# A change to a kernel

A Trainium2 kernel in raw Bass. Each change is traced through the code before it is run; then its result is given, and at the end why.

## The inputs

From the reference program:

~~~python
kernel_name = 'mk_seq_postln_d1_jaxref_r4_dfec09'
_drawn_inputs = setup_inputs
def setup_inputs(seed: int=0):
    np.random.seed(seed)
    _w = jnp.asarray
    def _L0_attn_setup():
        import jax, jax.numpy as jnp
        import numpy as np
        B, T, C = (4, 512, 256)
        NUM_HEADS = 16
        OUT_DIM = 256
        HEAD_DIM = OUT_DIM // NUM_HEADS
        key = jax.random.key(seed)
        kx, kk, kq, kv, kp = jax.random.split(key, 5)
        return {'x': jax.random.normal(kx, (B, T, C), dtype=jnp.float32), 'W_key': jax.random.normal(kk, (OUT_DIM, C), dtype=jnp.float32), 'W_query': jax.random.normal(kq, (OUT_DIM, C), dtype=jnp.float32), 'W_value': jax.random.normal(kv, (OUT_DIM, C), dtype=jnp.float32), 'W_proj': jax.random.normal(kp, (OUT_DIM, OUT_DIM), dtype=jnp.float32)}
    _L0_attn_in = _L0_attn_setup()
    def _L0_ffn_setup():
        import jax, jax.numpy as jnp
        import numpy as np
        DIM = 256
        NUM_EXPERTS = 8
        HIDDEN = 1024
        CAP_FACTOR = 2.0
        B, S = (4, 512)
        key = jax.random.key(seed)
        ks = jax.random.split(key, 6)
        scale_r = 1.0 / np.sqrt(DIM)
        scale_1 = 1.0 / np.sqrt(DIM)
        scale_2 = 1.0 / np.sqrt(HIDDEN)
        return {'x': jax.random.normal(ks[0], (B, S, DIM), dtype=jnp.float32), 'router_w': jax.random.uniform(ks[1], (NUM_EXPERTS, DIM), jnp.float32, -scale_r, scale_r), 'w1': jax.random.uniform(ks[2], (NUM_EXPERTS, DIM, HIDDEN), jnp.float32, -scale_1, scale_1), 'b1': jax.random.uniform(ks[3], (NUM_EXPERTS, HIDDEN), jnp.float32, -scale_1, scale_1), 'w2': jax.random.uniform(ks[4], (NUM_EXPERTS, HIDDEN, DIM), jnp.float32, -scale_2, scale_2), 'b2': jax.random.uniform(ks[5], (NUM_EXPERTS, DIM), jnp.float32, -scale_2, scale_2)}
    _L0_ffn_in = _L0_ffn_setup()
    _d = {'L0_attn_x': _L0_attn_in['x'], 'L0_attn_W_key': _L0_attn_in['W_key'], 'L0_attn_W_query': _L0_attn_in['W_query'], 'L0_attn_W_value': _L0_attn_in['W_value'], 'L0_attn_W_proj': _L0_attn_in['W_proj'], 'L0_ffn_router_w': _L0_ffn_in['router_w'], 'L0_ffn_w1': _L0_ffn_in['w1'], 'L0_ffn_b1': _L0_ffn_in['b1'], 'L0_ffn_w2': _L0_ffn_in['w2'], 'L0_ffn_b2': _L0_ffn_in['b2']}
    _x0 = _d['L0_attn_x']
    _d['L0_attn_x'] = jax.random.normal(jax.random.fold_in(jax.random.key(seed), 1), (8, 512, 256), dtype=_x0.dtype)
    del _x0
    return _d
def setup_inputs(seed=0):
    import zlib
    import numpy as np
    out = dict(_drawn_inputs(seed))
    spreads = {}
    factors = {'L0_ffn_b1': 8.0, 'L0_ffn_b2': 8.0}
    for name, (base, spread) in spreads.items():
        noise = np.random.default_rng([zlib.crc32(name.encode()), seed]).standard_normal(out[name].shape)
        drawn = base * np.exp(spread * noise) if base else spread * noise
        out[name] = jnp.asarray(drawn.astype(out[name].dtype))
    for name, factor in factors.items():
        out[name] = (out[name] * factor).astype(out[name].dtype)
    return out
~~~

## The kernel

This version passes the check below. Parts that the changes do not touch are left out, as marked.

~~~python
import numpy as np
import concourse.bass as bass
from concourse import mybir
from contextlib import ExitStack
F32 = mybir.dt.float32
F32R = mybir.dt.float32r
BF16 = mybir.dt.bfloat16
I32 = mybir.dt.int32
U32 = mybir.dt.uint32
ALU = mybir.AluOpType
ACT = mybir.ActivationFunctionType
AX = mybir.AxisListType
P = 128
B, T, C = 8, 512, 256
H, D = 16, 16
E, HID = 8, 1024
CAP = int(T * 2.0 / E) + 1
KC = C // P
TT = T // P
KH = HID // P
PAIRS = H // 2
GROUPS = H // 4
VW = 32
BIG_NEG = -1.0e30
EPS = 1e-5
S_SCALE = float(C) ** -1 * float(D) ** -0.5
O_SCALE = float(C) ** -0.5 * float(C) ** -0.5
K_PARTS = (0, 0, 1, 1, 0, 2)
Q_PARTS = (0, 1, 0, 1, 2, 0)
BLOCKS = len(K_PARTS) + len(Q_PARTS)
KQ = len(K_PARTS) * D
KM = KQ + 3
ST_UNITS = (((0, 0, 0),), ((0, 1, 0), (0, 3, 384)), ((0, 2, 0), (1, 2, 256)), ((1, 0, 0),), ((1, 1, 0), (1, 3, 384)))
UP = len(ST_UNITS)
ST_AT = {(h, kb): (u, c) for u, unit in enumerate(ST_UNITS) for h, kb, c in unit}
N_UNITS = [(qb, h - heads + 1, heads) for h in range(H) for qb, heads in ((3, 1), (2, 1), (1, 2), (0, 4)) if (h + 1) % heads == 0]
NU = len(N_UNITS)
N_QUARTER = NU // 4
ST_RING, N_RING, PT_RING = 2, 3, 4
STAGES = (
# ... lines 41 to 74 left out
)
NAT_LEAD = 3
HH = H // 2
EARLY = 6
ROUNDS = -(-CAP // 8)
CUTS_AT = ((B, 1), (B, 12))
ROUND_AT = [(B - 1, place) for place in (1, 2, 8, 11, 12, 16, 17, 23, 25, 26, 32, 38, 39)]
ROUND_AT += [(B, place) for place in (1, 5, 12, 16)]
STARTED = [(-2, stage, n) for stage in ("qk", "v", "stack") for n in range(4)]
STARTED += [(-1, "stack", 0), (-1, "nmcut", 0), (-1, "nm", 0)]
AV_PLACES = (4, 5, 6, 7)
BY_ACT = ("qk", "v", "nm", "ot")
BY_DVE = ("onorm", "proj", "pick", "picked")
def steps():
    for i in range(-3, B + 1):
        for g in range(4):
            nat_b, nat_0 = (4 * i + g + NAT_LEAD) // 4, (4 * i + g + NAT_LEAD) % 4 * N_QUARTER
            for k in range(10):
                if (i, g, k) == (-1, 3, 0):
                    yield "nmcut", 0, 0
                    yield "nm", 0, 0
                if 0 <= i < B:
                    yield "st", i, (2 * g) * UP + k
                if 0 <= nat_b < B:
                    for n in range(N_QUARTER * k // 10, N_QUARTER * (k + 1) // 10):
                        yield "nat", nat_b, nat_0 + n
                group = i * GROUPS + g - 1
                if k in AV_PLACES and 0 <= group < B * GROUPS:
                    yield "av", group, AV_PLACES.index(k)
                if (i, g, k) == (-2, 0, 0):
                    for stage, n in (("qk", 0), ("qk", 1), ("stack", 0), ("centre", 0), ("qk", 2), ("qk", 3), ("v", 0), ("v", 1), ("v", 2), ("v", 3)):
                        yield stage, 0, n
                if (i, g, k) == (-1, 2, 0):
                    yield "fold", 0, 0
                for gg, kk, stage, ahead, n in STAGES:
                    if (gg, kk) == (g, k) and 0 <= i + ahead < B and (i, stage, n) not in STARTED:
                        yield stage, i + ahead, n
                        if (i, stage, n) == (-1, "qk", 1):
                            yield "stack", 1, 0
                place = 10 * g + k
                if (i, place) == (B - 1, 1):
                    yield "pick", 0, 0
                if (i, place) in ROUND_AT:
                    yield "round", 0, ROUND_AT.index((i, place))
                if (i, place) in CUTS_AT:
                    yield "cut", 0, CUTS_AT.index((i, place))
                if (i, place) == (B, 17):
                    yield "picked", 0, 0
                    yield "fetch", 0, 0
def numbers(stages):
    return {x: n for n, x in enumerate(x for x in steps() if x[0] in stages)}
def pick_round(nc, link, pool, best, at, r):
    src, eight = pool[r % 2], slice(8 * r, 8 * r + 8)
    link(nc.vector.max(best[:, eight], src[:, :]))
    link(nc.vector.max_index(at[:, eight], best[:, eight], src[:, :]))
    if r + 1 < ROUNDS:
        link(nc.vector.match_replace(pool[(r + 1) % 2][:, :], best[:, eight], src[:, :], -1.0))
def weight_parts(ahead, name, slot):
    m, n = (KC, HID) if name == "w1" else (KH, C)
    both = ahead[name][:, slot, :].bitcast(F32R).rearrange("p (i m n) -> p i m n", i=2, m=m)
    return both[:, 0, :, :], both[:, 1, :, :]
def attention(nc, ctx, xt_d, x_d, wqkv_d, wp_d, wpn_d, rw_d, x1_d, acc_d, ident, scores, chosen, w1_d, w2_d, ahead):
    def sb(name, shape, dt):
        return ctx.enter_context(nc.sbuf_tensor(name, shape, dt))
    def pb(name, shape, dt=F32):
        return ctx.enter_context(nc.psum_tensor(name, shape, dt))
    def sem(name):
        return ctx.enter_context(nc.semaphore(name))
# ... lines 143 to 173 left out
    half = sb("half", [P, TT], F32)
# ... lines 175 to 184 left out
    av_ps = pb("av_ps", [P, T])
    stage_ps = [pb(f"stage_ps{n}", [P, T]) for n in range(2)]
    early = EARLY * E
    row_pool = [sb(f"row_pool{n}", [early, T], F32) for n in range(2)]
    best = sb("best", [early, 8 * ROUNDS], F32)
    best_at = sb("best_at", [early, 8 * ROUNDS], U32)
    best_f = sb("best_f", [early, 8 * ROUNDS], F32)
    base_i = sb("base_i", [P, EARLY], I32)
    w_in = sem("w_in")
    wp_in = sem("wp_in")
# ... lines 195 to 203 left out
    dve_step = sem("dve_step")
# ... lines 205 to 223 left out
    dve_ready = sem("dve_ready")
    dve_free = sem("dve_free")
# ... lines 226 to 231 left out
    scored = sem("scored")
    best_ready = sem("best_ready")
    left_in = sem("left_in")
    bases = sem("bases")
    part_d = nc.dram_tensor("part_d", [2, 2, 3, 2, P, T], BF16).ap()
    act_no, dve_no = numbers(BY_ACT), numbers(BY_DVE)
    banked = [x for x in steps() if x[0] in BY_ACT + BY_DVE]
    turn_no = {x: n for n, x in enumerate(banked)}
    def is_first(stage, b):
        return stage in ("qk", "v") and b == 0
    def stage_bank(stage, b, n):
        return st_ps[act_no[(stage, b, n)] % ST_RING] if is_first(stage, b) else stage_ps[turn_no[(stage, b, n)] % 2]
    block = ctx.enter_context(nc.Block())
    @block.sync
    def _(sp):
        def load_xt(b):
            sp.dma_start(xt[:, :, :], xt_d[:, b * T:(b + 1) * T].rearrange("(k p) n -> p k n", p=P)).then_inc(xt_in, 16)
# ... lines 249 to 251 left out
        for stage, b, n in steps():
# ... lines 253 to 270 left out
            elif stage == "stack":
# ... lines 272 to 275 left out
                for which, stack, blocks in ((0, qst, Q_PARTS), (1, kst, K_PARTS)):
                    for at, part in enumerate(blocks):
                        src = part_d[which, b % 2, part, n, :, :].rearrange("(h d) n -> d h n", d=D)
                        sp.dma_start(stack[at * D:(at + 1) * D, b % 2, HH * n:HH * (n + 1), :], src).then_inc(stack_in[n][b % 2], 16)
                if (b, n) == (B - 1, 1):
                    sp.wait_ge(x_split, B)
                    sp.wait_ge(qk_rest, 4 * B)
                    sp.dma_start(ahead["w1_raw"][:, :, :], w1_d[0].rearrange("(k p) n -> p k n", p=P)).then_inc(ahead["w1_in"], 16)
                    sp.dma_start(ahead["w2_raw"][:, :, :], w2_d[0].rearrange("(k p) n -> p k n", p=P)).then_inc(ahead["w2_in"], 16)
            elif stage == "picked":
                sp.wait_ge(best_ready, 1)
                sp.dma_start(chosen["left_f"][0:EARLY, :], best_f[:, P:P + 1]).then_inc(left_in, 16)
                sp.dma_start(chosen["left_gate"][0:EARLY, :], best[:, P:P + 1]).then_inc(left_in, 16)
            elif stage == "x1" and n == TT - 1:
                sp.wait_ge(x1_ready, TT * (b + 1))
                for dst in (x1_d, acc_d):
                    sp.dma_start(dst[b * T:(b + 1) * T, :].rearrange("(t p) n -> p t n", p=P), res[:, b % 2, :, :]).then_inc(x1_out, 16)
        sp.wait_ge(x1_out, 32 * B)
        sp.wait_ge(left_in, 32)
        sp.wait_ge(ahead["w1_in"], 16)
        sp.wait_ge(ahead["w2_in"], 16)
    @block.gpsimd
    def _(pool):
        made = [0]
        def link(ins):
            made[0] += 1
            ins.then_inc(pool_step, 1)
            pool.wait_ge(pool_step, made[0])
        link(nc.gpsimd.memset(ident[:, :], 0.0))
        link(nc.gpsimd.affine_select(out=ident[:, :], in_=ident[:, :], compare_op=ALU.not_equal, fill=1.0, base=0,
                                     pattern=[[-1, P]], channel_multiplier=1))
        nc.gpsimd.tensor_copy(ident_b[:, :], ident[:, :]).then_inc(consts, 1)
        nc.gpsimd.memset(mean_of[:, :], 1.0 / C).then_inc(rw_mean, 1)
        link(nc.gpsimd.memset(tri[:, :, :], 0.0))
        nc.gpsimd.affine_select(out=tri[:, 3, :], in_=tri[:, 3, :], compare_op=ALU.is_ge, fill=BIG_NEG, base=0,
                                pattern=[[-1, P]], channel_multiplier=1).then_inc(consts, 1)
        link(nc.gpsimd.memset(half[:, :], -0.5))
        link(nc.gpsimd.memset(zero[:, :], 0.0))
        nc.gpsimd.iota(base_i[:, :], pattern=[[T, EARLY]], base=0, channel_multiplier=0).then_inc(bases, 1)
        for stage, b, n in steps():
            if stage == "st":
                pool.wait_ge(exp_done, (b * PAIRS * UP) + n + 1)
# ... lines 318 to 321 left out
                nc.gpsimd.affine_select(out=x, in_=x, compare_op=ALU.is_ge, fill=0.0, base=0,
                                        pattern=[[0, len(tiles)], [1, P]], channel_multiplier=-1).then_inc(masked, 1)
            elif stage == "qk" and b:
                tile = 4 * b + n
# ... lines 326 to 366 left out
        for stage, b, n in steps():
# ... lines 368 to 429 left out
    def _(dve):
        made = [0]
        def link(ins):
            made[0] += 1
            ins.then_inc(dve_step, 1)
            dve.wait_ge(dve_step, made[0])
# ... lines 436 to 439 left out
        for stage, b, n in steps():
# ... lines 441 to 493 left out
            elif stage == "proj":
# ... lines 495 to 503 left out
                if n == TT - 1:
# ... lines 505 to 508 left out
                    made[0] += TT
                    dve.wait_ge(dve_step, made[0])
                    nc.vector.tensor_scalar_add(ve[:, :], mv[:, :, 1], EPS).then_inc(var_ready, 1)
            elif stage == "logit":
                u = scores[:, :, b, :]
                dve.wait_ge(dve_free, dve_no[("proj", b, TT - 1)] + 1)
                dve.wait_ge(rstd_ready, b + 1)
                link(nc.vector.tensor_reduce(out=lmax[:, :], in_=u, axis=AX.X, op=ALU.max))
                if b >= 1:
                    dve.wait_ge(lexp, b)
                link(nc.vector.tensor_tensor(lg[:, :, :], u, lmax[:, :].unsqueeze(2).to_broadcast([P, TT, E]), ALU.subtract))
                nc.vector.tensor_tensor(lg[:, :, :], lg[:, :, :], rstd[:, :].unsqueeze(2).to_broadcast([P, TT, E]), ALU.mult).then_inc(lg_ready, 1)
            elif stage == "pick":
                nc.vector.tensor_copy(row_pool[0][:, :], ps[0:early, :]).then_inc(dve_free, 1)
                dve.wait_ge(dve_free, dve_no[(stage, b, n)] + 1)
            elif stage == "round":
                pick_round(nc, link, row_pool, best, best_at, n)
                if n == ROUNDS - 1:
                    nc.vector.tensor_copy(best_f[:, :], best_at[:, :]).then_inc(best_ready, 1)
            elif stage == "picked":
                dve.wait_ge(bases, 1)
                src = ps[:, 0:2 * early].rearrange("p (a b e) -> p a b e", a=2, b=EARLY)
                link(nc.vector.tensor_tensor(chosen["tok_no"][:, 0:EARLY, :], src[:, 0, :, :],
                                             base_i[:, :].unsqueeze(2).to_broadcast([P, EARLY, E]), ALU.add))
                nc.vector.tensor_copy(chosen["gate"][:, 0:EARLY, :], src[:, 1, :, :]).then_inc(dve_free, 1)
            elif stage == "score":
                dve.wait_ge(lexp, b + 1)
                link(nc.vector.tensor_reduce(out=lsum[:, :], in_=lge[:, :, :], axis=AX.X, op=ALU.add))
                link(nc.vector.reciprocal(linv[:, :], lsum[:, :]))
                nc.vector.tensor_tensor(scores[:, :, b, :], lge[:, :, :], linv[:, :].unsqueeze(2).to_broadcast([P, TT, E]), ALU.mult).then_inc(scored, 1)
    @block.tensor
    def _(pe):
        pe.wait_ge(w_split, 1)
        for stage, b, n in steps():
# ... lines 543 to 647 left out
            elif stage == "proj":
# ... lines 649 to 653 left out
                for k in range(KC):
                    ins = nc.tensor.matmul(ps[:, 0:C + E], o_t[:, k, toks], wp[:, k, :], start=k == 0, stop=k == KC - 1)
                ins.then_inc(dve_ready, 1)
            elif stage == "pick":
                pe.wait_ge(scored, EARLY)
                for t in range(TT):
                    ins = nc.tensor.transpose(ps[0:early, t * P:(t + 1) * P],
                                              scores[:, t, 0:EARLY, :].rearrange("p b e -> p (b e)"), ident[:, :])
                ins.then_inc(dve_ready, 1)
            elif stage == "picked":
                pe.wait_ge(best_ready, 1)
                nc.tensor.transpose(ps[:, 0:early], best_f[:, 0:P], ident[0:early, 0:early])
                nc.tensor.transpose(ps[:, early:2 * early], best[:, 0:P], ident[0:early, 0:early]).then_inc(dve_ready, 1)
LEFT = B
CHUNKS = ((0, 1, 2), (3, 4, 5), (6, 7, LEFT))
NC = len(CHUNKS)
LATE = B - EARLY
JOBS = [(0, 0), (0, 1), (1, 0), (1, 1), (0, 2), (1, 2)] + [(e, c) for e in range(2, E - 1) for c in range(NC)]
JOBS += [(E - 1, c) for c in (2, 0, 1)]
NQ = len(JOBS)
H_RING, Y_RING, TOK_RING, G_RING = 3, 2, 3, 3
TURN_AT, FETCH_AT = 6, 5
SECOND_AT = ((0, 3), (0, 4))
PIECES = 4
LO_BY_POOL = 2
PICKED_AT = (2, 3)
ROUNDS_IN = (5, 6, 6)
DOWN_AT = (2, 5, 8)
def rows_of(tile):
    return B if tile == LEFT else P
def job(q):
    e, c = JOBS[q]
    return e, CHUNKS[c], sum(rows_of(j) for j in CHUNKS[c])
FIRST_JOB = {e: min(q for q in range(NQ) if JOBS[q][0] == e) for e in range(E)}
LAST_JOB = {e: max(q for q in range(NQ) if JOBS[q][0] == e) for e in range(E)}
FINISH = [((NQ - 2, 0), "load", 6), ((NQ - 2, 1), "load", 7), ((NQ - 2, 4), "norm", 6), ((NQ - 2, 7), "norm", 7),
# ... lines 690 to 692 left out
FIN_NO = {b: n for n, b in enumerate(b for _, stage, b in FINISH if stage == "load")}
FIN_OWN = 4
def low_at(stage, e, piece):
    q, m = cut_at("cut1" if stage == "low1" else "cut2", e)
    m += (2 if stage == "low1" else 3 if e > 1 else 5) + piece
    return q + m // (KH + 2), m % (KH + 2)
# ... lines 699 to 708 left out
def expert_steps():
    rounds = 0
    yield "turn", 0, 0
    yield "rows", 0, 0
    for q in range(-1, NQ):
        for m in range(KH + 2):
            if q + 1 < NQ and m < KH:
                yield "up", q + 1, m
            for e in range(1, E):
                for stage in ("cut1", "cut2"):
                    if (q, m) == cut_at(stage, e):
                        yield stage, e, 0
            if q + 1 < len(ROUNDS_IN) and (m + 1) * ROUNDS_IN[q + 1] // (KH + 1) > m * ROUNDS_IN[q + 1] // (KH + 1):
                yield "round", 0, rounds
                rounds += 1
            for at, stage, b in FINISH:
                if (q, m) == at:
                    yield stage, b, 0
            if (q, m) == PICKED_AT:
                yield "picked", 0, 0
            if m == (1 if q < 0 else TURN_AT) and q + 2 < NQ:
                yield "turn", q + 2, 0
            if m == FETCH_AT and TOK_RING <= q + 3 < NQ:
                yield "fetch", q + 3, 0
            if q >= 0 and m in DOWN_AT:
                yield "down", q, m // 3
            for e in range(1, E):
                for stage in ("low1", "low2"):
                    for piece in range(PIECES):
                        if (q, m) == low_at(stage, e, piece):
                            yield stage, e, piece
def adds_before():
    out = {}
    for q, (e, c) in enumerate(JOBS):
        for j in CHUNKS[c]:
            out[q, j] = {}
            for x in range(B + 1) if j == LEFT else (j, LEFT):
                adders = [JOBS[qq][0] for qq in range(q) if x in CHUNKS[JOBS[qq][1]]]
                out[q, j][x] = max([n + 1 for n, adder in enumerate(adders) if adder != e], default=0)
    return out
ADDS = adds_before()
def experts(nc, ctx, x1_d, acc_d, w1_d, b1_d, w2_d, b2_d, out_d, ident, scores, chosen, ahead):
    def sb(name, shape, dt):
        return ctx.enter_context(nc.sbuf_tensor(name, shape, dt))
    def sem(name):
        return ctx.enter_context(nc.semaphore(name))
    late = LATE * E
    tok_no, gate, left_f, left_gate = (chosen[n] for n in ("tok_no", "gate", "left_f", "left_gate"))
    row_pool = [sb(f"late_pool{n}", [late, T], F32) for n in range(2)]
    best = sb("late_best", [late, 8 * ROUNDS], F32)
    best_at = sb("late_best_at", [late, 8 * ROUNDS], U32)
    best_f = sb("late_best_f", [late, 8 * ROUNDS], F32)
    base_i = sb("late_base_i", [P, LATE, E], I32)
    lbase_i = sb("lbase_i", [B, E], I32)
    left_no = sb("left_no", [B, E], U32)
# ... lines 764 to 786 left out
    h_ps = [ctx.enter_context(nc.psum_tensor(f"h_ps{n}", [P, T], F32)) for n in range(H_RING)]
    y_ps = [ctx.enter_context(nc.psum_tensor(f"y_ps{n}", [P, T], F32)) for n in range(Y_RING)]
    tp_ps = [ctx.enter_context(nc.psum_tensor(f"tp_ps{n}", [P, T], F32)) for n in range(KC)]
    pick_ps = ctx.enter_context(nc.psum_tensor("pick_ps", [P, T], F32))
    rows_ready = sem("rows_ready")
    rows_taken = sem("rows_taken")
    dve_step2 = sem("dve_step2")
    bases = sem("bases2")
    best_ready = sem("best_ready2")
    best_t = sem("best_t")
    left_in = sem("left_in2")
    picked = sem("picked")
    bias_in = sem("bias_in")
    w1_in, w2_in = ahead["w1_in"], ahead["w2_in"]
    w1_top, w2_top = ahead["w1_top"], ahead["w2_top"]
# ... lines 802 to 819 left out
    def _(sp):
        def load_w1(e):
            sp.wait_ge(w1_cut, PIECES * e)
            sp.dma_start(w1_raw[:, :, :], w1_d[e].rearrange("(k p) n -> p k n", p=P)).then_inc(w1_in, 16)
        def load_w2(e):
            sp.wait_ge(w2_cut, PIECES * e)
            sp.dma_start(w2_raw[:, :, :], w2_d[e].rearrange("(k p) n -> p k n", p=P)).then_inc(w2_in, 16)
        sp.dma_start(b1[:, :, :], b1_d.rearrange("p (e m) -> p e m", e=E)).then_inc(bias_in, 16)
        sp.dma_start(b2[:, :, :], b2_d.rearrange("e c -> (e c)").rearrange("(o n) -> o n", o=1).to_broadcast([P, E * C])).then_inc(bias_in, 16)
        load_w1(1)
        load_w2(1)
        for stage, q, n in expert_steps():
            if stage == "low1" and n == PIECES - 1 and q + 1 < E:
                load_w1(q + 1)
            elif stage == "low2" and n == PIECES - 1 and q + 1 < E:
                load_w2(q + 1)
            elif stage == "load":
                at = FIN_NO[q]
                sp.wait_ge(added[q], 16 * E)
                sp.wait_ge(added[LEFT], 16 * E)
                if at >= FIN_OWN:
                    sp.wait_ge(w1_cut, PIECES * E)
                    sp.wait_ge(w2_cut, PIECES * E)
                sp.dma_start(fin[at], acc_d[q * T:(q + 1) * T, :].rearrange("(t p) n -> p t n", p=P)).then_inc(fin_in[at], 16)
            elif stage == "picked":
                sp.wait_ge(best_ready, 1)
                sp.dma_start(left_f[EARLY:B, :], best_f[:, P:P + 1]).then_inc(left_in, 16)
                sp.dma_start(left_gate[EARLY:B, :], best[:, P:P + 1]).then_inc(left_in, 16)
        sp.wait_ge(fin_out, 16 * B)
    @block.gpsimd
    def _(pool):
        def choice(e, j):
            return left_no[:, e:e + 1] if j == LEFT else tok_no[:, j, e:e + 1]
        def gather(q):
            e, tiles, _ = job(q)
            if q >= TOK_RING:
                pool.wait_ge(tp_done, KC * (q - TOK_RING + 1))
            if LEFT in tiles:
                pool.wait_ge(picked, 2)
            for at, j in enumerate(tiles):
                nc.gpsimd.indirect_dma_start(tok[q % TOK_RING][0:rows_of(j), at, :], None, x1_d[:, :],
                                             bass.IndirectOffsetOnAxis(ap=choice(e, j), axis=0)).then_inc(tok_in[q % TOK_RING], 16)
        nc.gpsimd.iota(base_i[:, :, :], pattern=[[T, LATE], [0, E]], base=EARLY * T, channel_multiplier=0).then_inc(bases, 1)
        nc.gpsimd.iota(lbase_i[:, :], pattern=[[0, E]], base=0, channel_multiplier=T).then_inc(bases, 1)
        nc.gpsimd.memset(half2[:, :], -0.5).then_inc(bases, 1)
        gather(2)
        for stage, q, n in expert_steps():
# ... lines 867 to 894 left out
        for stage, q, n in expert_steps():
# ... lines 896 to 924 left out
        def store(b, at):
            act.wait_ge(fin_done, TT * (at + 1))
            act.dma_start(out_d[b * T:(b + 1) * T, :].rearrange("(t p) n -> p t n", p=P), fin[at]).then_inc(fin_out, 16)
        for b, at in FIN_NO.items():
# ... lines 929 to 937 left out
    def _(dve):
        made = [0]
        def link(ins):
            made[0] += 1
            ins.then_inc(dve_step2, 1)
            dve.wait_ge(dve_step2, made[0])
        for stage, q, n in expert_steps():
            if stage == "turn":
                _, _, cols = job(q)
                for k in range(KC):
                    dve.wait_ge(tp_hi, KC * q + k + 1)
                    nc.vector.tensor_tensor(tt_lo[:, q % TOK_RING, k, 0:cols], tp_ps[k][:, 0:cols],
                                            tt_hi[:, q % TOK_RING, k, 0:cols].bitcast(F32), ALU.subtract).then_inc(tp_lo, 1)
            elif stage == "round":
                if n == 0:
                    dve.wait_ge(rows_ready, 1)
                    nc.vector.tensor_copy(row_pool[0][:, :], pick_ps[0:late, :]).then_inc(rows_taken, 1)
                    dve.wait_ge(rows_taken, 1)
                pick_round(nc, link, row_pool, best, best_at, n)
                if n == ROUNDS - 1:
                    nc.vector.tensor_copy(best_f[:, :], best_at[:, :]).then_inc(best_ready, 1)
            elif stage == "picked":
                dve.wait_ge(best_t, 1)
                dve.wait_ge(bases, 3)
                src = pick_ps[:, 0:2 * late].rearrange("p (a b e) -> p a b e", a=2, b=LATE)
                link(nc.vector.tensor_copy(gate[:, EARLY:B, :], src[:, 1, :, :]))
                nc.vector.tensor_tensor(tok_no[:, EARLY:B, :], src[:, 0, :, :], base_i[:, :, :], ALU.add).then_inc(picked, 1)
                dve.wait_ge(left_in, 32)
                nc.vector.tensor_tensor(left_no[:, :], left_f[:, :], lbase_i[:, :], ALU.add).then_inc(picked, 1)
            elif stage in ("low1", "low2"):
                name, raw, hi, lo, top, done = (("w1", w1_raw, w1_hi, w1_lo, w1_top, w1_cut) if stage == "low1" else
                                                ("w2", w2_raw, w2_hi, w2_lo, w2_top, w2_cut))
                dve.wait_ge(top, q + 1)
                nc.vector.tensor_tensor(piece_of(lo[q % 2], name, n), piece_of(raw, name, n),
                                        piece_of(hi[q % 2], name, n).bitcast(F32), ALU.subtract).then_inc(done, 1)
            elif stage == "up" and q >= LO_BY_POOL:
                _, _, cols = job(q)
# ... lines 975 to 1007 left out
    def _(pe):
        for stage, q, n in expert_steps():
# ... lines 1010 to 1018 left out
                                                  ident[0:rows, 0:rows])
                    ins.then_inc(tp_done, 1)
            elif stage == "rows":
                for t in range(TT):
                    ins = nc.tensor.transpose(pick_ps[0:late, t * P:(t + 1) * P], scores[:, t, EARLY:B, :].rearrange("p b e -> p (b e)"),
                                              ident[:, :])
                ins.then_inc(rows_ready, 1)
            elif stage == "picked":
                pe.wait_ge(best_ready, 1)
                nc.tensor.transpose(pick_ps[:, 0:late], best_f[:, 0:P], ident[0:late, 0:late])
                nc.tensor.transpose(pick_ps[:, late:2 * late], best[:, 0:P], ident[0:late, 0:late]).then_inc(best_t, 1)
            elif stage == "up":
                at = KH * q + n
                if n == 0:
# ... lines 1033 to 1057 left out
def build(nc, xt_d, x_d, wqkv_d, wp_d, wpn_d, rw_d, w1_d, b1_d, w2_d, b2_d, out_d):
    x1_d = nc.dram_tensor("x1", [B * T, C], F32).ap()
    acc_d = nc.dram_tensor("acc", [B * T, C], F32).ap()
    with ExitStack() as both:
        def sb(name, shape, dt):
            return both.enter_context(nc.sbuf_tensor(name, shape, dt))
        ident = sb("ident", [P, P], F32)
        scores = sb("scores", [P, TT, B, E], F32)
        chosen = {
            "tok_no": sb("tok_no", [P, B, E], U32),
            "gate": sb("gate", [P, B, E], F32),
            "left_f": sb("left_f", [B, E], F32),
            "left_gate": sb("left_gate", [B, E], F32),
        }
        ahead = {
# ... lines 1073 to 1078 left out
            "w1_top": both.enter_context(nc.semaphore("w1_top")),
            "w2_top": both.enter_context(nc.semaphore("w2_top")),
            "w1_cut": both.enter_context(nc.semaphore("w1_cut")),
            "w2_cut": both.enter_context(nc.semaphore("w2_cut")),
            "w1_in": both.enter_context(nc.semaphore("w1_in")),
            "w2_in": both.enter_context(nc.semaphore("w2_in")),
            "tok_in0": both.enter_context(nc.semaphore("tok_in0")),
            "tok_in1": both.enter_context(nc.semaphore("tok_in1")),
        }
        with ExitStack() as ctx:
            attention(nc, ctx, xt_d, x_d, wqkv_d, wp_d, wpn_d, rw_d, x1_d, acc_d, ident, scores, chosen, w1_d, w2_d, ahead)
        with ExitStack() as ctx:
            experts(nc, ctx, x1_d, acc_d, w1_d, b1_d, w2_d, b2_d, out_d, ident, scores, chosen, ahead)
def kernel(L0_attn_x, L0_attn_W_key, L0_attn_W_query, L0_attn_W_value, L0_attn_W_proj,
           L0_ffn_router_w, L0_ffn_w1, L0_ffn_b1, L0_ffn_w2, L0_ffn_b2):
    import concourse.bacc as bacc
    from concourse.bass_utils import run_bass_kernel_spmd
    x = np.asarray(L0_attn_x).reshape(B * T, C)
    wqkv = np.concatenate([np.asarray(L0_attn_W_query).T, np.asarray(L0_attn_W_key).T, np.asarray(L0_attn_W_value).T], axis=1)
    arrays = {
        "in_xt": x.T,
        "in_x": x,
        "in_wqkv": wqkv,
        "in_wp": np.asarray(L0_attn_W_proj).T,
        "in_wpn": np.asarray(L0_attn_W_proj),
        "in_rw": np.asarray(L0_ffn_router_w).T,
        "in_w1": np.asarray(L0_ffn_w1),
        "in_b1": np.asarray(L0_ffn_b1).reshape(E, KH, P).transpose(2, 0, 1).reshape(P, E * KH),
        "in_w2": np.asarray(L0_ffn_w2),
        "in_b2": np.asarray(L0_ffn_b2),
    }
    arrays = {n: np.ascontiguousarray(a) for n, a in arrays.items()}
    nc = bacc.Bacc("TRN2", target_bir_lowering=False, num_devices=1)
    args = [nc.dram_tensor(n, a.shape, mybir.dt.from_np(a.dtype), kind="ExternalInput").ap() for n, a in arrays.items()]
    out = nc.dram_tensor("out_0", (B * T, C), F32, kind="ExternalOutput").ap()
    build(nc, *args, out)
    r = run_bass_kernel_spmd(nc, [arrays], core_ids=[0])
    return r.results[0]["out_0"].reshape(B, T, C)
~~~

## The check

Each version is built for the chip and then run in the instruction-level simulator with its race detector on. The run must end, and the outputs must be finite and agree with the reference within bounds. A version can fail by a data race, a semaphore race, a deadlock, NaN or inf, wrong values, a read of memory that it has not written, or a refusal by the build. The simulator fills memory that was never written with NaN and refuses most reads of bytes that still belong to an earlier tile.

## Change 1, to the kernel above

~~~diff
--- before.py
+++ after.py
@@ -75,11 +75,14 @@
 )
 NAT_LEAD = 3
 HH = H // 2
+HALF = T // 2
+B_AT = 64
 EARLY = 6
 ROUNDS = -(-CAP // 8)
-CUTS_AT = ((B, 1), (B, 12))
-ROUND_AT = [(B - 1, place) for place in (1, 2, 8, 11, 12, 16, 17, 23, 25, 26, 32, 38, 39)]
-ROUND_AT += [(B, place) for place in (1, 5, 12, 16)]
+CUTS_AT = ((B, 4), (B, 12))
+PICK_AT = ((B - 2, 33), (B - 2, 35), (B, 3))
+ROUND_AT = [(B - 2, place) for place in (37, 39)]
+ROUND_AT += [(B - 1, place) for place in (2, 8, 11, 12, 14, 16, 18, 20, 23, 25, 27, 29, 31, 34, 37)]
 STARTED = [(-2, stage, n) for stage in ("qk", "v", "stack") for n in range(4)]
 STARTED += [(-1, "stack", 0), (-1, "nmcut", 0), (-1, "nm", 0)]
 AV_PLACES = (4, 5, 6, 7)
@@ -112,14 +115,17 @@
                         if (i, stage, n) == (-1, "qk", 1):
                             yield "stack", 1, 0
                 place = 10 * g + k
-                if (i, place) == (B - 1, 1):
+                if (i, place) == PICK_AT[0]:
+                    yield "halved", 0, 0
+                if (i, place) == PICK_AT[1]:
                     yield "pick", 0, 0
                 if (i, place) in ROUND_AT:
                     yield "round", 0, ROUND_AT.index((i, place))
                 if (i, place) in CUTS_AT:
                     yield "cut", 0, CUTS_AT.index((i, place))
-                if (i, place) == (B, 17):
+                if (i, place) == PICK_AT[2]:
                     yield "picked", 0, 0
+                    yield "joined", 0, 0
                     yield "fetch", 0, 0
 def numbers(stages):
     return {x: n for n, x in enumerate(x for x in steps() if x[0] in stages)}
@@ -129,11 +135,27 @@
     link(nc.vector.max_index(at[:, eight], best[:, eight], src[:, :]))
     if r + 1 < ROUNDS:
         link(nc.vector.match_replace(pool[(r + 1) % 2][:, :], best[:, eight], src[:, :], -1.0))
+def take_halves(nc, halves, scores, seqs):
+    n = (seqs.stop - seqs.start) * E
+    for half in range(2):
+        yield nc.vector.tensor_copy(halves[:, :, half * B_AT:half * B_AT + n],
+                                    scores[:, 2 * half:2 * half + 2, seqs, :].rearrange("p t b e -> p t (b e)"))
+def put_halves(nc, ps, halves, n, ident):
+    for t in range(2):
+        ins = nc.tensor.transpose(ps[0:B_AT + n, t * P:(t + 1) * P], halves[:, t, 0:B_AT + n], ident[:, :])
+    return ins
+def turn_halves(nc, ps, best_f, best, n, ident):
+    b = slice(B_AT, B_AT + n)
+    for at, (rows, x) in enumerate(((slice(0, n), best_f), (slice(0, n), best), (b, best_f), (b, best))):
+        first, last = (0, P) if at < 2 else (1, 0)
+        nc.tensor.transpose(ps[:, at * n:(at + 1) * n], x[rows, first:first + P], ident[rows, rows])
+        ins = nc.tensor.transpose(ps[0:1, (4 + at) * n:(5 + at) * n], x[rows, last:last + 1], ident[rows, rows])
+    return ins
 def weight_parts(ahead, name, slot):
     m, n = (KC, HID) if name == "w1" else (KH, C)
     both = ahead[name][:, slot, :].bitcast(F32R).rearrange("p (i m n) -> p i m n", i=2, m=m)
     return both[:, 0, :, :], both[:, 1, :, :]
-def attention(nc, ctx, xt_d, x_d, wqkv_d, wp_d, wpn_d, rw_d, x1_d, acc_d, ident, scores, chosen, w1_d, w2_d, ahead):
+def attention(nc, ctx, xt_d, x_d, wqkv_d, wp_d, wpn_d, rw_d, x1_d, acc_d, ident, mirror, halves, scores, chosen, w1_d, w2_d, ahead):
     def sb(name, shape, dt):
         return ctx.enter_context(nc.sbuf_tensor(name, shape, dt))
     def pb(name, shape, dt=F32):
@@ -185,10 +207,18 @@
     av_ps = pb("av_ps", [P, T])
     stage_ps = [pb(f"stage_ps{n}", [P, T]) for n in range(2)]
     early = EARLY * E
-    row_pool = [sb(f"row_pool{n}", [early, T], F32) for n in range(2)]
-    best = sb("best", [early, 8 * ROUNDS], F32)
-    best_at = sb("best_at", [early, 8 * ROUNDS], U32)
-    best_f = sb("best_f", [early, 8 * ROUNDS], F32)
+    both_halves = B_AT + early
+    row_pool = [sb(f"row_pool{n}", [both_halves, HALF], F32) for n in range(2)]
+    best = sb("best", [both_halves, 8 * ROUNDS], F32)
+    best_at = sb("best_at", [both_halves, 8 * ROUNDS], U32)
+    best_f = sb("best_f", [both_halves, 8 * ROUNDS], F32)
+    sides = sb("sides", [P, 4 * early], F32)
+    ends = sb("ends", [1, 4 * early], F32)
+    first_side = sb("first_side", [P, early], F32)
+    no = sb("no", [P, early], F32)
+    end_gate = sb("end_gate", [1, early], F32)
+    end_side = sb("end_side", [1, early], F32)
+    end_no = sb("end_no", [1, early], F32)
     base_i = sb("base_i", [P, EARLY], I32)
     w_in = sem("w_in")
     wp_in = sem("wp_in")
@@ -232,6 +262,10 @@
     scored = sem("scored")
     best_ready = sem("best_ready")
     left_in = sem("left_in")
+    left_out = sem("left_out")
+    halved = sem("halved")
+    sides_in = sem("sides_in")
+    mirrored = sem("mirrored")
     bases = sem("bases")
     part_d = nc.dram_tensor("part_d", [2, 2, 3, 2, P, T], BF16).ap()
     act_no, dve_no = numbers(BY_ACT), numbers(BY_DVE)
@@ -283,9 +317,9 @@
                     sp.dma_start(ahead["w1_raw"][:, :, :], w1_d[0].rearrange("(k p) n -> p k n", p=P)).then_inc(ahead["w1_in"], 16)
                     sp.dma_start(ahead["w2_raw"][:, :, :], w2_d[0].rearrange("(k p) n -> p k n", p=P)).then_inc(ahead["w2_in"], 16)
             elif stage == "picked":
-                sp.wait_ge(best_ready, 1)
-                sp.dma_start(chosen["left_f"][0:EARLY, :], best_f[:, P:P + 1]).then_inc(left_in, 16)
-                sp.dma_start(chosen["left_gate"][0:EARLY, :], best[:, P:P + 1]).then_inc(left_in, 16)
+                sp.wait_ge(left_out, 2)
+                sp.dma_start(chosen["left_f"][0:EARLY, :], end_no[:, :]).then_inc(left_in, 16)
+                sp.dma_start(chosen["left_gate"][0:EARLY, :], end_gate[:, :]).then_inc(left_in, 16)
             elif stage == "x1" and n == TT - 1:
                 sp.wait_ge(x1_ready, TT * (b + 1))
                 for dst in (x1_d, acc_d):
@@ -311,7 +345,11 @@
                                 pattern=[[-1, P]], channel_multiplier=1).then_inc(consts, 1)
         link(nc.gpsimd.memset(half[:, :], -0.5))
         link(nc.gpsimd.memset(zero[:, :], 0.0))
-        nc.gpsimd.iota(base_i[:, :], pattern=[[T, EARLY]], base=0, channel_multiplier=0).then_inc(bases, 1)
+        nc.gpsimd.iota(base_i[:, :], pattern=[[T, EARLY]], base=HALF, channel_multiplier=0).then_inc(bases, 1)
+        nc.gpsimd.memset(halves[:, :, :], 0.0).then_inc(bases, 1)
+        link(nc.gpsimd.memset(mirror[:, :], 0.0))
+        nc.gpsimd.affine_select(out=mirror[:, :], in_=mirror[:, :], compare_op=ALU.not_equal, fill=1.0, base=1 - P,
+                                pattern=[[1, P]], channel_multiplier=1).then_inc(bases, 1)
         for stage, b, n in steps():
             if stage == "st":
                 pool.wait_ge(exp_done, (b * PAIRS * UP) + n + 1)
@@ -518,19 +556,44 @@
                     dve.wait_ge(lexp, b)
                 link(nc.vector.tensor_tensor(lg[:, :, :], u, lmax[:, :].unsqueeze(2).to_broadcast([P, TT, E]), ALU.subtract))
                 nc.vector.tensor_tensor(lg[:, :, :], lg[:, :, :], rstd[:, :].unsqueeze(2).to_broadcast([P, TT, E]), ALU.mult).then_inc(lg_ready, 1)
+            elif stage == "halved":
+                dve.wait_ge(bases, 3)
+                dve.wait_ge(scored, EARLY)
+                for ins in take_halves(nc, halves, scores, slice(0, EARLY)):
+                    ins.then_inc(halved, 1)
             elif stage == "pick":
-                nc.vector.tensor_copy(row_pool[0][:, :], ps[0:early, :]).then_inc(dve_free, 1)
+                nc.vector.tensor_copy(row_pool[0][:, :], ps[0:both_halves, 0:HALF]).then_inc(dve_free, 1)
                 dve.wait_ge(dve_free, dve_no[(stage, b, n)] + 1)
             elif stage == "round":
                 pick_round(nc, link, row_pool, best, best_at, n)
                 if n == ROUNDS - 1:
                     nc.vector.tensor_copy(best_f[:, :], best_at[:, :]).then_inc(best_ready, 1)
             elif stage == "picked":
-                dve.wait_ge(bases, 1)
-                src = ps[:, 0:2 * early].rearrange("p (a b e) -> p a b e", a=2, b=EARLY)
-                link(nc.vector.tensor_tensor(chosen["tok_no"][:, 0:EARLY, :], src[:, 0, :, :],
-                                             base_i[:, :].unsqueeze(2).to_broadcast([P, EARLY, E]), ALU.add))
-                nc.vector.tensor_copy(chosen["gate"][:, 0:EARLY, :], src[:, 1, :, :]).then_inc(dve_free, 1)
+                nc.vector.tensor_copy(sides[:, :], ps[:, 0:4 * early]).then_inc(sides_in, 1)
+                nc.vector.tensor_copy(ends[:, :], ps[0:1, 4 * early:8 * early]).then_inc(sides_in, 1)
+            elif stage == "joined":
+                ps = stage_bank("picked", b, n)
+                second = [ps[:, 8 * early + at * early:8 * early + (at + 1) * early] for at in range(2)]
+                gate = chosen["gate"][:, 0:EARLY, :].rearrange("p b e -> p (b e)")
+                dve.wait_ge(sides_in, 2)
+                dve.wait_ge(mirrored, 1)
+                nc.vector.tensor_tensor(first_side[:, :], sides[:, early:2 * early], second[1], ALU.is_ge).then_inc(dve_step, 1)
+                nc.vector.tensor_tensor(gate, sides[:, early:2 * early], second[1], ALU.max).then_inc(dve_step, 1)
+                nc.vector.scalar_tensor_tensor(no[:, :], sides[:, 0:early], -float(HALF), second[0], ALU.add, ALU.subtract).then_inc(dve_step, 1)
+                made[0] += 3
+                dve.wait_ge(dve_step, made[0])
+                link(nc.vector.tensor_tensor(no[:, :], no[:, :], first_side[:, :], ALU.mult))
+                link(nc.vector.tensor_tensor(no[:, :], no[:, :], second[0], ALU.add))
+                nc.vector.tensor_tensor(chosen["tok_no"][:, 0:EARLY, :], no[:, :].rearrange("p (b e) -> p b e", b=EARLY),
+                                        base_i[:, :].unsqueeze(2).to_broadcast([P, EARLY, E]), ALU.add).then_inc(dve_free, 1)
+                a_no, a_by, b_no, b_by = (ends[:, at * early:(at + 1) * early] for at in range(4))
+                nc.vector.tensor_tensor(end_side[:, :], a_by, b_by, ALU.is_ge).then_inc(dve_step, 1)
+                nc.vector.tensor_tensor(end_gate[:, :], a_by, b_by, ALU.max).then_inc(left_out, 1)
+                nc.vector.scalar_tensor_tensor(end_no[:, :], a_no, -float(HALF), b_no, ALU.add, ALU.subtract).then_inc(dve_step, 1)
+                made[0] += 2
+                dve.wait_ge(dve_step, made[0])
+                link(nc.vector.tensor_tensor(end_no[:, :], end_no[:, :], end_side[:, :], ALU.mult))
+                nc.vector.scalar_tensor_tensor(end_no[:, :], end_no[:, :], float(HALF), b_no, ALU.add, ALU.add).then_inc(left_out, 1)
             elif stage == "score":
                 dve.wait_ge(lexp, b + 1)
                 link(nc.vector.tensor_reduce(out=lsum[:, :], in_=lge[:, :, :], axis=AX.X, op=ALU.add))
@@ -656,14 +719,16 @@
                 ins.then_inc(dve_ready, 1)
             elif stage == "pick":
                 pe.wait_ge(scored, EARLY)
-                for t in range(TT):
-                    ins = nc.tensor.transpose(ps[0:early, t * P:(t + 1) * P],
-                                              scores[:, t, 0:EARLY, :].rearrange("p b e -> p (b e)"), ident[:, :])
-                ins.then_inc(dve_ready, 1)
+                pe.wait_ge(halved, 2)
+                put_halves(nc, ps, halves, early, ident).then_inc(dve_ready, 1)
             elif stage == "picked":
                 pe.wait_ge(best_ready, 1)
-                nc.tensor.transpose(ps[:, 0:early], best_f[:, 0:P], ident[0:early, 0:early])
-                nc.tensor.transpose(ps[:, early:2 * early], best[:, 0:P], ident[0:early, 0:early]).then_inc(dve_ready, 1)
+                turn_halves(nc, ps, best_f, best, early, ident).then_inc(dve_ready, 1)
+            elif stage == "joined":
+                pe.wait_ge(sides_in, 2)
+                pe.wait_ge(bases, 3)
+                nc.tensor.matmul(stage_bank("picked", b, n)[:, 8 * early:10 * early], mirror[:, :], sides[:, 2 * early:4 * early],
+                                 start=True, stop=True).then_inc(mirrored, 1)
 LEFT = B
 CHUNKS = ((0, 1, 2), (3, 4, 5), (6, 7, LEFT))
 NC = len(CHUNKS)
@@ -676,7 +741,7 @@
 SECOND_AT = ((0, 3), (0, 4))
 PIECES = 4
 LO_BY_POOL = 2
-PICKED_AT = (2, 3)
+PICKED_AT, JOINED_AT = (2, 3), (2, 4)
 ROUNDS_IN = (5, 6, 6)
 DOWN_AT = (2, 5, 8)
 def rows_of(tile):
@@ -726,6 +791,8 @@
                     yield stage, b, 0
             if (q, m) == PICKED_AT:
                 yield "picked", 0, 0
+            if (q, m) == JOINED_AT:
+                yield "joined", 0, 0
             if m == (1 if q < 0 else TURN_AT) and q + 2 < NQ:
                 yield "turn", q + 2, 0
             if m == FETCH_AT and TOK_RING <= q + 3 < NQ:
@@ -747,17 +814,25 @@
                 out[q, j][x] = max([n + 1 for n, adder in enumerate(adders) if adder != e], default=0)
     return out
 ADDS = adds_before()
-def experts(nc, ctx, x1_d, acc_d, w1_d, b1_d, w2_d, b2_d, out_d, ident, scores, chosen, ahead):
+def experts(nc, ctx, x1_d, acc_d, w1_d, b1_d, w2_d, b2_d, out_d, ident, mirror, halves, scores, chosen, ahead):
     def sb(name, shape, dt):
         return ctx.enter_context(nc.sbuf_tensor(name, shape, dt))
     def sem(name):
         return ctx.enter_context(nc.semaphore(name))
     late = LATE * E
     tok_no, gate, left_f, left_gate = (chosen[n] for n in ("tok_no", "gate", "left_f", "left_gate"))
-    row_pool = [sb(f"late_pool{n}", [late, T], F32) for n in range(2)]
-    best = sb("late_best", [late, 8 * ROUNDS], F32)
-    best_at = sb("late_best_at", [late, 8 * ROUNDS], U32)
-    best_f = sb("late_best_f", [late, 8 * ROUNDS], F32)
+    both_halves = B_AT + late
+    row_pool = [sb(f"late_pool{n}", [both_halves, HALF], F32) for n in range(2)]
+    best = sb("late_best", [both_halves, 8 * ROUNDS], F32)
+    best_at = sb("late_best_at", [both_halves, 8 * ROUNDS], U32)
+    best_f = sb("late_best_f", [both_halves, 8 * ROUNDS], F32)
+    sides = sb("late_sides", [P, 4 * late], F32)
+    ends = sb("late_ends", [1, 4 * late], F32)
+    first_side = sb("late_first_side", [P, late], F32)
+    no = sb("late_no", [P, late], F32)
+    end_gate = sb("late_end_gate", [1, late], F32)
+    end_side = sb("late_end_side", [1, late], F32)
+    end_no = sb("late_end_no", [1, late], F32)
     base_i = sb("late_base_i", [P, LATE, E], I32)
     lbase_i = sb("lbase_i", [B, E], I32)
     left_no = sb("left_no", [B, E], U32)
@@ -795,6 +870,10 @@
     best_ready = sem("best_ready2")
     best_t = sem("best_t")
     left_in = sem("left_in2")
+    left_out = sem("left_out2")
+    halved = sem("halved2")
+    sides_in = sem("sides_in2")
+    mirrored = sem("mirrored2")
     picked = sem("picked")
     bias_in = sem("bias_in")
     w1_in, w2_in = ahead["w1_in"], ahead["w2_in"]
@@ -841,10 +920,10 @@
                     sp.wait_ge(w1_cut, PIECES * E)
                     sp.wait_ge(w2_cut, PIECES * E)
                 sp.dma_start(fin[at], acc_d[q * T:(q + 1) * T, :].rearrange("(t p) n -> p t n", p=P)).then_inc(fin_in[at], 16)
-            elif stage == "picked":
-                sp.wait_ge(best_ready, 1)
-                sp.dma_start(left_f[EARLY:B, :], best_f[:, P:P + 1]).then_inc(left_in, 16)
-                sp.dma_start(left_gate[EARLY:B, :], best[:, P:P + 1]).then_inc(left_in, 16)
+            elif stage == "joined":
+                sp.wait_ge(left_out, 2)
+                sp.dma_start(left_f[EARLY:B, :], end_no[:, :]).then_inc(left_in, 16)
+                sp.dma_start(left_gate[EARLY:B, :], end_gate[:, :]).then_inc(left_in, 16)
         sp.wait_ge(fin_out, 16 * B)
     @block.gpsimd
     def _(pool):
@@ -859,7 +938,7 @@
             for at, j in enumerate(tiles):
                 nc.gpsimd.indirect_dma_start(tok[q % TOK_RING][0:rows_of(j), at, :], None, x1_d[:, :],
                                              bass.IndirectOffsetOnAxis(ap=choice(e, j), axis=0)).then_inc(tok_in[q % TOK_RING], 16)
-        nc.gpsimd.iota(base_i[:, :, :], pattern=[[T, LATE], [0, E]], base=EARLY * T, channel_multiplier=0).then_inc(bases, 1)
+        nc.gpsimd.iota(base_i[:, :, :], pattern=[[T, LATE], [0, E]], base=EARLY * T + HALF, channel_multiplier=0).then_inc(bases, 1)
         nc.gpsimd.iota(lbase_i[:, :], pattern=[[0, E]], base=0, channel_multiplier=T).then_inc(bases, 1)
         nc.gpsimd.memset(half2[:, :], -0.5).then_inc(bases, 1)
         gather(2)
@@ -941,6 +1020,8 @@
             made[0] += 1
             ins.then_inc(dve_step2, 1)
             dve.wait_ge(dve_step2, made[0])
+        for ins in take_halves(nc, halves, scores, slice(EARLY, B)):
+            ins.then_inc(halved, 1)
         for stage, q, n in expert_steps():
             if stage == "turn":
                 _, _, cols = job(q)
@@ -951,17 +1032,31 @@
             elif stage == "round":
                 if n == 0:
                     dve.wait_ge(rows_ready, 1)
-                    nc.vector.tensor_copy(row_pool[0][:, :], pick_ps[0:late, :]).then_inc(rows_taken, 1)
+                    nc.vector.tensor_copy(row_pool[0][:, :], pick_ps[0:both_halves, 0:HALF]).then_inc(rows_taken, 1)
                     dve.wait_ge(rows_taken, 1)
                 pick_round(nc, link, row_pool, best, best_at, n)
                 if n == ROUNDS - 1:
                     nc.vector.tensor_copy(best_f[:, :], best_at[:, :]).then_inc(best_ready, 1)
             elif stage == "picked":
                 dve.wait_ge(best_t, 1)
-                dve.wait_ge(bases, 3)
-                src = pick_ps[:, 0:2 * late].rearrange("p (a b e) -> p a b e", a=2, b=LATE)
-                link(nc.vector.tensor_copy(gate[:, EARLY:B, :], src[:, 1, :, :]))
-                nc.vector.tensor_tensor(tok_no[:, EARLY:B, :], src[:, 0, :, :], base_i[:, :, :], ALU.add).then_inc(picked, 1)
+                nc.vector.tensor_copy(sides[:, :], pick_ps[:, 0:4 * late]).then_inc(sides_in, 1)
+                nc.vector.tensor_copy(ends[:, :], pick_ps[0:1, 4 * late:8 * late]).then_inc(sides_in, 1)
+            elif stage == "joined":
+                second = [pick_ps[:, (8 + at) * late:(9 + at) * late] for at in range(2)]
+                dve.wait_ge(sides_in, 2)
+                a_no, a_by, b_no, b_by = (ends[:, at * late:(at + 1) * late] for at in range(4))
+                link(nc.vector.tensor_tensor(end_side[:, :], a_by, b_by, ALU.is_ge))
+                nc.vector.tensor_tensor(end_gate[:, :], a_by, b_by, ALU.max).then_inc(left_out, 1)
+                link(nc.vector.scalar_tensor_tensor(end_no[:, :], a_no, -float(HALF), b_no, ALU.add, ALU.subtract))
+                link(nc.vector.tensor_tensor(end_no[:, :], end_no[:, :], end_side[:, :], ALU.mult))
+                nc.vector.scalar_tensor_tensor(end_no[:, :], end_no[:, :], float(HALF), b_no, ALU.add, ALU.add).then_inc(left_out, 1)
+                dve.wait_ge(mirrored, 1)
+                link(nc.vector.tensor_tensor(first_side[:, :], sides[:, late:2 * late], second[1], ALU.is_ge))
+                link(nc.vector.tensor_tensor(gate[:, EARLY:B, :].rearrange("p b e -> p (b e)"), sides[:, late:2 * late], second[1], ALU.max))
+                link(nc.vector.scalar_tensor_tensor(no[:, :], sides[:, 0:late], -float(HALF), second[0], ALU.add, ALU.subtract))
+                link(nc.vector.tensor_tensor(no[:, :], no[:, :], first_side[:, :], ALU.mult))
+                link(nc.vector.tensor_tensor(no[:, :], no[:, :], second[0], ALU.add))
+                nc.vector.tensor_tensor(tok_no[:, EARLY:B, :], no[:, :].rearrange("p (b e) -> p b e", b=LATE), base_i[:, :, :], ALU.add).then_inc(picked, 1)
                 dve.wait_ge(left_in, 32)
                 nc.vector.tensor_tensor(left_no[:, :], left_f[:, :], lbase_i[:, :], ALU.add).then_inc(picked, 1)
             elif stage in ("low1", "low2"):
@@ -1019,14 +1114,15 @@
                                                   ident[0:rows, 0:rows])
                     ins.then_inc(tp_done, 1)
             elif stage == "rows":
-                for t in range(TT):
-                    ins = nc.tensor.transpose(pick_ps[0:late, t * P:(t + 1) * P], scores[:, t, EARLY:B, :].rearrange("p b e -> p (b e)"),
-                                              ident[:, :])
-                ins.then_inc(rows_ready, 1)
+                pe.wait_ge(halved, 2)
+                put_halves(nc, pick_ps, halves, late, ident).then_inc(rows_ready, 1)
             elif stage == "picked":
                 pe.wait_ge(best_ready, 1)
-                nc.tensor.transpose(pick_ps[:, 0:late], best_f[:, 0:P], ident[0:late, 0:late])
-                nc.tensor.transpose(pick_ps[:, late:2 * late], best[:, 0:P], ident[0:late, 0:late]).then_inc(best_t, 1)
+                turn_halves(nc, pick_ps, best_f, best, late, ident).then_inc(best_t, 1)
+            elif stage == "joined":
+                pe.wait_ge(sides_in, 2)
+                nc.tensor.matmul(pick_ps[:, 8 * late:10 * late], mirror[:, :], sides[:, 2 * late:4 * late],
+                                 start=True, stop=True).then_inc(mirrored, 1)
             elif stage == "up":
                 at = KH * q + n
                 if n == 0:
@@ -1062,6 +1158,8 @@
         def sb(name, shape, dt):
             return both.enter_context(nc.sbuf_tensor(name, shape, dt))
         ident = sb("ident", [P, P], F32)
+        mirror = sb("mirror", [P, P], F32)
+        halves = sb("halves", [P, 2, P], F32)
         scores = sb("scores", [P, TT, B, E], F32)
         chosen = {
             "tok_no": sb("tok_no", [P, B, E], U32),
@@ -1086,9 +1184,9 @@
             "tok_in1": both.enter_context(nc.semaphore("tok_in1")),
         }
         with ExitStack() as ctx:
-            attention(nc, ctx, xt_d, x_d, wqkv_d, wp_d, wpn_d, rw_d, x1_d, acc_d, ident, scores, chosen, w1_d, w2_d, ahead)
+            attention(nc, ctx, xt_d, x_d, wqkv_d, wp_d, wpn_d, rw_d, x1_d, acc_d, ident, mirror, halves, scores, chosen, w1_d, w2_d, ahead)
         with ExitStack() as ctx:
-            experts(nc, ctx, x1_d, acc_d, w1_d, b1_d, w2_d, b2_d, out_d, ident, scores, chosen, ahead)
+            experts(nc, ctx, x1_d, acc_d, w1_d, b1_d, w2_d, b2_d, out_d, ident, mirror, halves, scores, chosen, ahead)
 def kernel(L0_attn_x, L0_attn_W_key, L0_attn_W_query, L0_attn_W_value, L0_attn_W_proj,
            L0_ffn_router_w, L0_ffn_w1, L0_ffn_b1, L0_ffn_w2, L0_ffn_b2):
     import concourse.bacc as bacc
~~~

### Trace

1. The diff, hunk by hunk.
 - Constants: `HALF`=256, `B_AT`=64, `CUTS_AT`, `PICK_AT`, `ROUND_AT`.
 - `steps()`: new stages "halved" and "joined"; "pick" and "picked" move earlier.
 - Helpers `take_halves`, `put_halves`, `turn_halves`.
 - Attention tensors: `row_pool` becomes [112,256]; `best*` get 112 rows; new `sides`, `ends`, `first_side`, `no`, `end_*`; semaphores `left_out`, `halved`, `sides_in`, `mirrored`.
 - SP: left DMAs read `end_no` and `end_gate`.
 - Pool: `base_i` starts at HALF, `halves` memset, `mirror` built, `bases` reaches 3.
 - DVE and PE: halved, pick, picked, joined.
 - Experts: the same scheme with late=16 (80 rows) on `pick_ps`, `JOINED_AT`, `base_i` base plus HALF, and `dve.wait_ge(bases, 3)` deleted from "picked".
 - `build`: `mirror` and `halves` shared by both phases.

2. Counts. CAP = 129 and ROUNDS = 17. `ROUND_AT` holds 2 + 15 = 17 entries, so `n == ROUNDS - 1` falls at (7,37), before "picked" at (8,3). The first round (6,37) follows pick (6,35). Each half has 256 entries and gives its best 136, which covers 129. No round is missing.

3. Selection arithmetic. With both halves descending, the top 129 of the union are max(A[i], B[128-i]) for i = 0..128. `turn_halves` puts A[0..127] on partitions from `first`=0 and A[128] as the end; for B it puts B[1..128] and the end B[0]. The mirror has 1 where p + i + 1 - 128 = 0, so output partition i takes p = 127-i, which is B[128-i]. Partition 0 gives B[128], partition 127 gives B[1], and the end compares A[128] with B[0]. The pairing is complete.

4. Token numbers. First side: (a-256-b)*1+b = a-256; `base_i` = 512*seq+256 gives a+512*seq. Second side: b+256+512*seq. Ends: a, or b+256, then `lbase_i` adds 512*seq. Late base is 6*512+256. Negative intermediates stay in fp32 `no`. Slot order changes, but each slot's gate and token come from the same side, so the chosen set is preserved.

5. Layout. `halves` columns 0:48 and 64:112 hold tokens 0..255 and 256..511; 48:64 are memset to zero before `dve.wait_ge(bases, 3)`. In experts columns 16:48 hold early scores, finite, and their rows are never transposed back. `ps` columns early: sides 0:192, ends 192:384, mirrored 384:480, under 512. Late: 64, 128, 160. No unwritten byte is read here: `ends` reads only partition 0, which every [n,1] transpose wrote.

6. Operand legality. `first_side`, `gate` and `no` each take one SBUF and one PSUM input, meeting the skill page's PSUM limit for VectorE. All start at partition 0. The left DMA goes [1,48] to [6,8], equal element count in b*8+e order; the old one went [48,1] to [6,8]. PE operands at 64:112 have `x[rows]` and `ident[rows, rows]` on the same partitions. These are acceptable forms.

7. Is attention's new handshake able to deadlock? PE "picked" increments `dve_ready`; DVE copies twice, `sides_in`=2; PE "joined" waits 2 and increments `mirrored`; DVE proceeds and issues `dve_free` on `tok_no`, after `gate` and all reads of `second` were waited for through `dve_step`. SP waits `left_out` 2, met by `end_gate` and the last `end_no`. The cycle does not exist. DVE "halved" at (6,33) waits `scored` 6, which DVE itself increments; it needs score of batch 5 earlier in the steps. The last av of batch 5 is at i=6, g=0, places 4 to 7, so this is feasible, but the STAGES lines are left out and cannot settle it.

8. Does reuse of the picked bank stay safe? The mirror matmul writes only after both copies. The `dve_free` increment for "picked" comes after the last PSUM read, so a later turn of that bank under the number of "picked" is safe. The fetch stage's wait is left out; `tok_no` is completed at `dve_free`.

9. PE writes inside `turn_halves`. At 0 and 1 contract over rows 0:48 (row tile at 0); at 2 and 3 over 64:112 (row tile at 64). All eight write the same bank at output partition 0 with no wait between. The Trainium skill's PSUM page says different row tiles may not access one bank at the same time, and that software must synchronize them. The second [48,1] transpose of `best` rows 0:48 is directly followed by the transpose of `best_f[64:112, 1:129]` into the same bank and, at partition 0, the same quadrant. The previous code used only rows from 0 here. This is a bank conflict hazard on the chip, in both phases; it counts if the detector models row tiles.

10. Experts, the removed wait. Pool writes `late_base_i` and `lbase_i` with `.then_inc(bases, 1)`. Old DVE "picked" had `dve.wait_ge(bases, 3)` before reading `base_i`. New "picked" has none, and "joined" waits, apart from `link`'s waits on DVE's own `dve_step2`, only `sides_in` 2, `mirrored` 1 and `left_in` 32. `mirrored` comes from PE, `sides_in` from DVE, `left_in` from SP's DMAs; none is incremented by the two iotas. So `tok_no` reads `base_i`, and `left_no` reads `lbase_i`, without a direct wait on the writer.

11. Could another chain order them? Pool does work for jobs 0 and 1 (`LO_BY_POOL = 2`) that PE presumably consumes before (2,4), so PE's `mirrored` may carry a later Pool instruction's completion. Each Q7 core works through Pool instructions in order, so in time the iotas are long done. Whether that counts as ordering depends on left-out Pool lines and on treating a later completion as covering an earlier one. The kernel's own style, where the independent gate write is put through `link` before `picked` is incremented, gives no reliance on that. No printed line closes this read.

12. Other experts waits. DVE `take_halves` runs first after the block boundary, `halved`=2 releases PE "rows", and `rows_taken` precedes the rounds. The `turn_halves` write to `pick_ps` follows `best_ready`, after the row copy. Left DMAs wait on `left_out` 2, and DVE waits for 32 only after both increments. These close.

13. Space. Attention gains about 1536 + 2496 - 2048 = 1984 bytes per partition; the total cannot be formed from the printed lines.

14. Weighing. The arithmetic and the attention handshake hold. Two places stay open, both data races: the reads of `late_base_i` and `lbase_i` whose `bases` wait was deleted, and the two row tiles writing one bank back to back. The first is the stronger. A chain through Pool's up work could cover it, leaving a substantial chance of a pass. The forecast is a race.

Verdict before the run: it fails with a data race (chance of passing: 42 in 100).

### Result

The version failed with a data race.

~~~text
PsumBankConflict: PSUM bank conflict (core 0): PE WRITE(stage_ps1) and the earlier PE WRITE(stage_ps1) both use PSUM bank 7, partitions 0-31, and nothing orders them: the earlier instruction is PE instruction #2212 and engine PE is only synchronized with PE instructions through #2201. PSUM collision: two Tensor Engine matmuls from different row tiles (stationary operands at SBUF partitions 0 and 64, tiling mode 64x128) write the same PSUM bank quadrant (partitions 0-0 and 0-127) without ordering. The PE array runs different row tiles of one tiling mode concurrently; on trn2 this is NRT error 1004 (PSUM_COLLISION) at 4 or more fp32 columns per matmul and silently wrong sums at 1-2 columns.
Prior Instruction I-7906 :  PE Matmult out=[dt.float32@stage_ps1_set+240:[[512, 1], [1, 48]]] in=[dt.float32@ident_set:[[128, 48], [1, 48]], dt.float32@best_set+128:[[136, 48], [1, 1]]] start_tensor_calc=True stop_tensor_calc=True is_transpose=True tile_size=(64, 32) tile_position=(0, 0) 
Current Instruction I-7907 :  PE Matmult out=[dt.float32@stage_ps1_set+96:[[512, 128], [1, 48]]] in=[dt.float32@ident_set+8256:[[128, 48], [1, 48]], dt.float32@best_f_set+8705:[[136, 48], [1, 128]]] start_tensor_calc=True stop_tensor_calc=True is_transpose=True tile_size=(64, 128) tile_position=(64, 0) 
~~~

## Trying a fix

Step 9 found it: I-7906 (row tile 0, column 240) and I-7907 (row tile 64, column 96) write stage_ps1 unordered. `turn_halves` needs a completion wait between its pairs, in both phases. Step 10's deleted `bases` wait leaves another read without printed ordering; it returns.

~~~diff
--- before.py
+++ after.py
@@ -145,5 +145,5 @@
         ins = nc.tensor.transpose(ps[0:B_AT + n, t * P:(t + 1) * P], halves[:, t, 0:B_AT + n], ident[:, :])
     return ins
-def turn_halves(nc, ps, best_f, best, n, ident):
+def turn_halves(nc, pe, side_turned, ps, best_f, best, n, ident):
     b = slice(B_AT, B_AT + n)
     for at, (rows, x) in enumerate(((slice(0, n), best_f), (slice(0, n), best), (b, best_f), (b, best))):
@@ -151,4 +151,7 @@
         nc.tensor.transpose(ps[:, at * n:(at + 1) * n], x[rows, first:first + P], ident[rows, rows])
         ins = nc.tensor.transpose(ps[0:1, (4 + at) * n:(5 + at) * n], x[rows, last:last + 1], ident[rows, rows])
+        if at == 1:
+            ins.then_inc(side_turned, 1)
+            pe.wait_ge(side_turned, 1)
     return ins
 def weight_parts(ahead, name, slot):
@@ -267,4 +270,5 @@
     sides_in = sem("sides_in")
     mirrored = sem("mirrored")
+    side_turned = sem("side_turned")
     bases = sem("bases")
     part_d = nc.dram_tensor("part_d", [2, 2, 3, 2, P, T], BF16).ap()
@@ -724,5 +728,5 @@
             elif stage == "picked":
                 pe.wait_ge(best_ready, 1)
-                turn_halves(nc, ps, best_f, best, early, ident).then_inc(dve_ready, 1)
+                turn_halves(nc, pe, side_turned, ps, best_f, best, early, ident).then_inc(dve_ready, 1)
             elif stage == "joined":
                 pe.wait_ge(sides_in, 2)
@@ -875,4 +879,5 @@
     sides_in = sem("sides_in2")
     mirrored = sem("mirrored2")
+    side_turned = sem("side_turned2")
     picked = sem("picked")
     bias_in = sem("bias_in")
@@ -1052,4 +1057,5 @@
                 nc.vector.scalar_tensor_tensor(end_no[:, :], end_no[:, :], float(HALF), b_no, ALU.add, ALU.add).then_inc(left_out, 1)
                 dve.wait_ge(mirrored, 1)
+                dve.wait_ge(bases, 3)
                 link(nc.vector.tensor_tensor(first_side[:, :], sides[:, late:2 * late], second[1], ALU.is_ge))
                 link(nc.vector.tensor_tensor(gate[:, EARLY:B, :].rearrange("p b e -> p (b e)"), sides[:, late:2 * late], second[1], ALU.max))
@@ -1119,5 +1125,5 @@
             elif stage == "picked":
                 pe.wait_ge(best_ready, 1)
-                turn_halves(nc, pick_ps, best_f, best, late, ident).then_inc(best_t, 1)
+                turn_halves(nc, pe, side_turned, pick_ps, best_f, best, late, ident).then_inc(best_t, 1)
             elif stage == "joined":
                 pe.wait_ge(sides_in, 2)
~~~

The last transpose from row tile 0 raises a fresh semaphore once per phase, and PE waits for it before the first transpose from row tile 64, so no two row tiles meet in the bank. Matmuls complete in order, so one increment covers all four. PE waits only on its own earlier work, and all three `bases` increments precede Pool's loop, so no deadlock arises. The remaining risks are two more semaphores and a hidden fault in left-out lines. Chance of passing: 84 in 100.

The patched version passed the check.

The passing run confirms that one completion wait between the row-tile pairs closes the reported conflict, and the late phase passes through the same helper; the patched version was not run on a chip. The patch cures the fault and gives up the overlap of the two row tiles. The restored `dve.wait_ge(bases, 3)` was never run alone, so its need is unproven. It precedes both reads, of `base_i` and of `lbase_i`.

## Why change 1 failed

Two TensorE writes from different row tiles of one tiling mode into one PSUM bank and quadrant collide, and software must order them; neither issue order nor disjoint columns does so. The message and the Trainium skill's page "PSUM — Partial Sum Buffer" both give the rule. Before the change both transposes took `ident[0:early, 0:early]` and rows from partition 0, hence one row tile. A chip would be harmed too: the page measures error 1004 at four or more fp32 columns, and these writes have 48.

The trace in hindsight. The cause ranked first was not the reported one; step 9 had the real pair, down to the two adjacent transposes, and decides the case.

Step 14 is false at "The first is the stronger": the row-tile conflict of step 9 follows from printed lines and the PSUM page alone, while the `bases` race depends on left-out Pool lines. That no `bases` race is reported does not clear it, since the reported conflict lies in the attention phase, ahead of those reads.

The patched version puts the wait of step 10 back, so its pass does not show whether the reads were ordered without it; steps 10 and 11 stay open on that point.

The message settles step 9's doubt whether the detector models row tiles. The late phase of the failing version was not run to its own conflict. Steps 7, 8 and 11 rested partly on left-out lines, step 11 also on a guess.

To carry over. When a change makes TensorE transposes or matmuls use different row tiles of one tiling mode, with operands that start at partitions such as 0 and 64, check whether they write the same PSUM bank and quadrant with no wait between them for the earlier one's completion; disjoint columns and issue order do not protect them.
